# A change to a kernel

A Trainium2 kernel in Tile. Each change is traced through the code before it is run; then its result is given, and at the end why.

## The inputs

The reference program's inputs, by name, type and shape:

~~~text
x: float32 [2, 2048, 512]
ctx_1024: float32 [2, 128, 512]
mask_BxSxS2_ik1: int32 [2, 2048, 128]
L0_xattn_Wq: float32 [512, 1024]
L0_xattn_bq: float32 [1024]
L0_xattn_Wk: float32 [512, 1024]
L0_xattn_bk: float32 [1024]
L0_xattn_Wv: float32 [512, 1024]
L0_xattn_bv: float32 [1024]
L0_xattn_Wo: float32 [1024, 512]
L0_xattn_bo: float32 [512]
L0_xattn_gamma: float32 [512]
L0_xattn_beta: float32 [512]
L1_xattn_Wq: float32 [512, 512]
L1_xattn_Wk: float32 [512, 512]
L1_xattn_Wv: float32 [512, 512]
L1_xattn_Wo: float32 [512, 512]
L1_xattn_bo: float32 [512]
L1_xattn_ln_gamma: float32 [512]
L1_xattn_ln_beta: float32 [512]
~~~

## The kernel

This version passes the check below.

~~~python
import math
from contextlib import ExitStack
import concourse.bass as bass
import concourse.tile as tile
from concourse import mybir
from concourse.masks import make_identity
from concourse._compat import with_exitstack
F32 = mybir.dt.float32
AF = mybir.ActivationFunctionType
ALU = mybir.AluOpType
AX = mybir.AxisListType
PSUM = bass.MemoryType.PSUM
DRAM = bass.MemoryType.DRAM
P = 128
TB = 512
NQ = TB // P
EPS_LN = 1e-5
EPS_SM = 1e-15
@with_exitstack
def two_cross_attentions(
    ctx: ExitStack,
    tc: tile.TileContext,
    x: bass.AP,
    xT: bass.AP,
    cT: bass.AP,
    maskT: bass.AP,
    wq0: bass.AP,
    bq0: bass.AP,
    wk0: bass.AP,
    bk0: bass.AP,
    wv0: bass.AP,
    bv0: bass.AP,
    wo0: bass.AP,
    bo0: bass.AP,
    g0: bass.AP,
    b0: bass.AP,
    g0c: bass.AP,
    b0c: bass.AP,
    wq1: bass.AP,
    wq1n: bass.AP,
    wk1: bass.AP,
    wv1: bass.AP,
    wo1: bass.AP,
    bo1: bass.AP,
    g1: bass.AP,
    b1: bass.AP,
    out: bass.AP,
):
    nc = tc.nc
    B, S, D = x.shape
    K = maskT.shape[1]
    E = wv0.shape[1]
    H = 16
    DK = E // H
    HD = D // H
    assert K == P and DK == 64 and HD == 32
    ND = D // P
    NE = E // P
    NG = H // 4
    SPB = S // TB
    NB = B * SPB
    scaling = 1.0 / math.sqrt(HD)
    def where(t):
        return t // SPB, (t % SPB) * TB
    E_ = mybir.EngineType
    ctx.enter_context(
        tc.manual_schedule(engines={E_.PE, E_.Activation, E_.DVE, E_.Pool, E_.SP})
    )
    const = ctx.enter_context(tc.tile_pool(name="const", bufs=1))
    xs = ctx.enter_context(tc.tile_pool(name="xs", bufs=4))
    dram = ctx.enter_context(tc.tile_pool(name="dram", bufs=1, space=DRAM))
    p_sc = ctx.enter_context(tc.tile_pool(name="p_sc", bufs=1, space=PSUM))
    p_mm = ctx.enter_context(tc.tile_pool(name="p_mm", bufs=2, space=PSUM))
    p_av = ctx.enter_context(tc.tile_pool(name="p_av", bufs=2, space=PSUM))
    def sc_tiles(name, shape):
        return [p_sc.tile([P, *shape], F32, tag=f"sc{n}", name=f"{name}_{n}") for n in range(2)]
    def mm_tile(name):
        return p_mm.tile([P, TB], F32, tag="mm", name=name)
    def av_tile(name):
        return p_av.tile([P, TB], F32, tag="av", name=name)
    ident = const.tile([P, P], F32, tag="ident", name="ident")
    make_identity(nc, ident)
    mhalf = const.tile([P, 1], F32, tag="mhalf", name="mhalf")
    nc.vector.memset(mhalf, -0.5)
    ones = const.tile([P, 32], F32, tag="ones", name="ones")
    nc.vector.memset(ones, 1.0)
    idle = mm_tile("idle")
    for _ in range(6):
        nc.tensor.matmul(idle[:, :P], ident, ident, start=True, stop=True)
    one_row = const.tile([4, P], F32, tag="one_row", name="one_row")
    nc.vector.memset(one_row, 1.0)
    sel = const.tile([P, NG, K], F32, tag="sel", name="sel")
    for g in range(NG):
        for r in range(4):
            rows = slice(32 * r, 32 * (r + 1))
            nc.vector.tensor_scalar(
                sel[rows, g, :], ident[rows, 32 * r + g : 32 * r + g + 1].to_broadcast([32, K]),
                -1.0, None, ALU.mult,
            )
    rel = const.tile([P, 1], F32, tag="rel", name="rel")
    ncs = const.tile([P, NB * NE], F32, tag="ncs", name="ncs")
    k1 = const.tile([P, NG, B * K], F32, tag="k1", name="k1")
    v1 = const.tile([P, B, D], F32, tag="v1", name="v1")
    wide = const.tile([P, 2 * ND, TB], F32, tag="wide", name="wq0")
    wq0s = wide.rearrange("p c m -> p (c m)").rearrange("p (n c m) -> p n c m", n=NG, c=ND)
    def chunks(w):
        return w.rearrange("(c p) m -> p c m", p=P)
    def columns(pool, v, name, queue=nc.sync):
        sb = pool.tile(list(v.shape), F32, tag=name, name=name)
        queue.dma_start(sb, v)
        return sb
    def row(pool, v, name, tag=None):
        sb = pool.tile([P, v.shape[1]], F32, tag=tag or name, name=name)
        nc.sync.dma_start(sb, v.partition_broadcast(P).rearrange("p o m -> p (o m)"))
        return sb
    u_dram = {
        (t, g): dram.tile([P, 2 * TB], F32, tag=f"u_{t}_{g}", name=f"u_{t}_{g}")
        for t in range(NB)
        for g in range(NG)
    }
    top_dram = {
        (t, g): dram.tile([P, 2], F32, tag=f"top_{t}_{g}", name=f"top_{t}_{g}")
        for t in range(NB)
        for g in range(NG)
    }
    rows_dram = [dram.tile([2 * NG, 4, TB], F32, tag=f"rows_{t}", name=f"rows_{t}") for t in range(NB)]
    halves = [range(0, NB // 2), range(NB // 2, NB)]
    den_dram = [
        dram.tile([len(h) * H, TB], F32, tag=f"den_{n}", name=f"den_{n}") for n, h in enumerate(halves)
    ]
    r_dram = [
        dram.tile([len(h) * H, TB], F32, tag=f"r_{n}", name=f"r_{n}") for n, h in enumerate(halves)
    ]
    def den_rows(of, t, g):
        r0 = (t % (NB // 2)) * H + 4 * g
        return of[t // (NB // 2)][r0 : r0 + 4, :]
    fours = ctx.enter_context(tc.tile_pool(name="fours", bufs=4))
    big = ctx.enter_context(tc.tile_pool(name="big", bufs=4))
    eight = ctx.enter_context(tc.tile_pool(name="eight", bufs=8))
    four = ctx.enter_context(tc.tile_pool(name="four", bufs=4))
    uTs, rs, zs, ys, open0 = {}, {}, {}, {}, {}
    def fetch_u(t, g):
        u = big.tile([P, 2, TB], F32, tag="big", name=f"uT_{t}_{g}")
        nc.sync.dma_start(u.rearrange("p j q -> p (j q)"), u_dram[t, g])
        uTs[t, g] = u
    def fetch_r(t, g):
        r = four.tile([P, TB], F32, tag="q", name=f"r_{t}_{g}")
        nc.sync.dma_start(r, den_rows(r_dram, t, g).unsqueeze(1).to_broadcast([4, 32, TB]))
        rs[t, g] = r
    def normalise(t, g):
        u, r = uTs[t, g], rs.pop((t, g))
        nc.gpsimd.tensor_tensor(u, u, r.unsqueeze(1).to_broadcast([P, 2, TB]), ALU.mult)
    def load_residual(t, i):
        b, q0 = where(t)
        z = eight.tile([P, D], F32, tag="z", name=f"z_{t}_{i}")
        nc.sync.dma_start(z, x[b, q0 + i * P : q0 + (i + 1) * P, :])
        zs[t, i] = z
    def residual(t, i):
        nc.gpsimd.tensor_tensor(zs[t, i], zs[t, i], bo0s, ALU.add)
    all_sums = {}
    def sums0(n, pool, tag, bufs):
        all_sums[n] = pool.tile([P, TB], F32, tag=tag, bufs=bufs, name=f"sums0_{n}")
        nc.sync.dma_start(all_sums[n][n * P // 2 : (n + 1) * P // 2, :], den_dram[n])
    def reciprocals0(n):
        rows = slice(n * P // 2, (n + 1) * P // 2)
        sums = all_sums[n][rows, :]
        nc.vector.tensor_scalar(sums, sums, rel[rows, :], None, ALU.add)
        nc.vector.reciprocal(sums, sums)
        nc.sync.dma_start(r_dram[n], sums)
    with tc.tile_pool(name="w1", bufs=1) as w1, tc.tile_pool(name="a2", bufs=2) as a2, tc.tile_pool(
        name="a3", bufs=3
    ) as a3, tc.tile_pool(name="a4", bufs=4) as a4:
        cTs = w1.tile([P, ND, B * K], F32, tag="cT", name="cT")
        first = w1.tile([P, 2 * ND, TB], F32, tag="first", name="wk0")
        wk0s = first.rearrange("p c m -> p (c m)").rearrange("p (n c m) -> p n c m", n=NG, c=ND)
        for c in (slice(0, 2), slice(2, 4)):
            nc.scalar.dma_start(cTs[:, c, :], cT[:, c, :])
            nc.sync.dma_start(wk0s[:, 0, c, :], wk0[:, 0, c, :])
        bk0s = columns(w1, bk0, "bk0", nc.scalar)
        bq0s = columns(w1, bq0, "bq0", nc.scalar)
        def load_x(t):
            b, q0 = where(t)
            pool, tag = (big, "big") if t // 2 % 2 else (xs, "xt")
            tiles = []
            for h in range(2):
                xt = pool.tile([P, 2, TB], F32, tag=tag, name=f"xt_{t}_{h}")
                nc.sync.dma_start(xt, xT[b, q0 // TB, h])
                tiles.append(xt)
            xts[t] = tiles
        def load_mask(t):
            b, q0 = where(t)
            m = a4.tile([P, TB], F32, tag="mask", name=f"mask_{t}")
            nc.gpsimd.dma_start(m, maskT[b, :, q0 : q0 + TB])
            return m
        xts = {}
        load_x(0)
        nc.sync.dma_start(wq0s[:, 0], wq0[:, 0])
        bo1s = row(eight, bo1, "bo1", "z")
        b0s = row(const, b0, "b0")
        nc.gpsimd.tensor_tensor(b0s, b0s, bo1s, ALU.add)
        masks = {0: load_mask(0), 1: load_mask(1)}
        load_x(1)
        wv0s = []
        for c in range(ND):
            w = big.tile([P, 2, TB], F32, tag="big", name=f"wv0_{c}")
            wv0s.append(w.rearrange("p n q -> p (n q)"))
            nc.sync.dma_start(wv0s[c], wv0[c * P : (c + 1) * P, :])
        bv0s = [row(eight, bv0[:, n * TB : (n + 1) * TB], f"bv0_{n}", "z") for n in range(E // TB)]
        for n in range(1, NG):
            nc.sync.dma_start(wk0s[:, n], wk0[:, n])
            nc.sync.dma_start(wq0s[:, n], wq0[:, n])
        k0 = w1.tile([P, NE, B * K], F32, tag="k0", name="k0")
        v0 = w1.tile([P, B, E], F32, tag="v0", name="v0")
        def keys0(e):
            ps = mm_tile(f"psk0_{e}")
            for c in range(ND):
                nc.tensor.matmul(
                    ps[:, : B * K], wk0s[:, e // 2, c, (e % 2) * P : (e % 2 + 1) * P], cTs[:, c, :],
                    start=(c == 0), stop=(c == ND - 1),
                )
            nc.scalar.activation(
                k0[:, e, :], ps[:, : B * K], AF.Identity, bias=bk0s[:, e : e + 1]
            )
        def values0(b, n):
            ps = mm_tile(f"psv0_{b}_{n}")
            at = slice(n * TB, (n + 1) * TB)
            for c in range(ND):
                nc.tensor.matmul(
                    ps, cTs[:, c, b * K : (b + 1) * K], wv0s[c][:, at],
                    start=(c == 0), stop=(c == ND - 1),
                )
            nc.vector.tensor_tensor(v0[:, b, at], ps, bv0s[n], ALU.add)
        s1 = w1.tile([P, NG, 2, P], F32, tag="s1", name="s1")
        s2 = w1.tile([P, NG, 2, P], F32, tag="s2", name="s2")
        s4 = w1.tile([P, NG, 2, P], F32, tag="s4", name="s4")
        db0 = w1.tile([P, NE], F32, tag="db0", name="db0")
        def halves0(g):
            return [
                [wq0s[:, g, 2 * k : 2 * k + 2, m * P : (m + 1) * P] for k in range(2)]
                for m in range(2)
            ]
        def weight_sums(g):
            (a11, a12), (a21, a22) = halves0(g)
            nc.vector.tensor_tensor(s1[:, g], a21, a22, ALU.add)
            nc.vector.tensor_tensor(a21, a11, a21, ALU.subtract)
            nc.vector.tensor_tensor(s2[:, g], s1[:, g], a11, ALU.subtract)
            nc.vector.tensor_tensor(s4[:, g], a12, s2[:, g], ALU.subtract)
        token_sums = {}
        def sums_tile(p, n, c):
            return eight.tile([P, TB], F32, tag="z", name=f"t{n}_{p}_{c}")
        def token_sums_1(p):
            (b11, _), (b12, b22) = xts[2 * p], xts[2 * p + 1]
            for c in range(2):
                t1, t2 = sums_tile(p, 1, c), sums_tile(p, 2, c)
                nc.vector.tensor_tensor(t1, b12[:, c], b11[:, c], ALU.subtract)
                nc.vector.tensor_tensor(t2, b22[:, c], t1, ALU.subtract)
                token_sums[p, c] = t1, t2
        def token_sums_2(p):
            (_, b21), (b12, b22) = xts[2 * p], xts[2 * p + 1]
            for c in range(2):
                t1, t2 = token_sums[p, c]
                nc.vector.tensor_tensor(b12[:, c], b22[:, c], b12[:, c], ALU.subtract)
                t4 = sums_tile(p, 4, c)
                nc.vector.tensor_tensor(t4, b21[:, c], t2, ALU.subtract)
                token_sums[p, c] = t1, t2, t4
        queries = {}
        def queries0(t, e):
            ps = mm_tile(f"psq0_{t}_{e}")
            for c in range(ND):
                nc.tensor.matmul(
                    ps, wq0s[:, e // 2, c, (e % 2) * P : (e % 2 + 1) * P], xts[t][c // 2][:, c % 2, :],
                    start=(c == 0), stop=(c == ND - 1),
                )
            q = four.tile([P, TB], F32, tag="q", name=f"q0_{t}_{e}")
            nc.scalar.activation(q, ps, AF.Identity, bias=bq0s[:, e : e + 1])
            queries[t, e] = q
        def queries_pair(p, g, before):
            a, b = 2 * p, 2 * p + 1
            e0, e1 = 2 * g, 2 * g + 1
            (a11, a12), (a21, a22) = halves0(g)
            (b11, b21), (b12, b22) = xts[a], xts[b]
            t1, t2, t4 = zip(*(token_sums[p, c] for c in range(2)))
            def product(n, w, x, tile_of):
                ps = tile_of(f"ps{n}_{p}_{g}")
                for c in range(2):
                    nc.tensor.matmul(
                        ps, w[:, c, :], x[c] if isinstance(x, tuple) else x[:, c, :],
                        start=(c == 0), stop=(c == 1),
                    )
                return ps
            def q_tile(t, e):
                queries[t, e] = four.tile([P, TB], F32, tag="q", name=f"q0_{t}_{e}")
                return queries[t, e]
            def add(out, ps, sb, bias=None):
                if bias is None:
                    nc.vector.tensor_tensor(out, ps, sb, ALU.add)
                else:
                    nc.vector.scalar_tensor_tensor(
                        out=out, in0=ps, scalar=bias, in1=sb, op0=ALU.add, op1=ALU.add
                    )
            less1 = db0[:, e0 : e0 + 1]
            c11 = q_tile(a, e0)
            ps = product(1, a11, b11, mm_tile)
            nc.scalar.activation(c11, ps, AF.Identity, bias=bq0s[:, e1 : e1 + 1])
            exponentials0(*before[0])
            c12 = q_tile(b, e0)
            add(c12, product(6, s2[:, g], t2, mm_tile), c11)
            c21 = q_tile(a, e1)
            add(c21, product(7, a21, b12, av_tile), c12)
            add(c11, product(2, a12, b21, av_tile), c11, less1)
            exponentials0(*before[1])
            c22 = q_tile(b, e1)
            ps = product(5, s1[:, g], t1, mm_tile)
            add(c22, ps, c21)
            add(c12, ps, c12, less1)
            add(c21, product(4, a22, t4, mm_tile), c21)
            add(c12, product(3, s4[:, g], b22, av_tile), c12)
        tops0, probs0 = {}, {}
        last4 = w1.tile([P, 4], F32, tag="last4", name="last4")
        order = [(2 * p + n, g) for p in range(NB // 2) for g in range(NG) for n in range(2)]
        def scores0(t, g):
            b, _ = where(t)
            st = sc_tiles(f"st_{t}_{g}", [2, TB])
            for n in range(2):
                q = queries.pop((t, 2 * g + n))
                for j in range(2):
                    rows = slice(j * DK, (j + 1) * DK)
                    nc.tensor.matmul(
                        st[n][:, j, :], k0[rows, 2 * g + n, b * K : (b + 1) * K], q[rows, :],
                        start=True, stop=True,
                    )
            pair = fours.tile([P, 2, 2, TB], F32, tag="p1", name=f"sm_{t}_{g}")
            n0 = 2 * (order.index((t, g)) - len(order) + 2)
            if n0 >= 0:
                top = last4[:, n0 : n0 + 2]
            else:
                top = a2.tile([P, 2], F32, tag="top", name=f"top_{t}_{g}")
            for n in range(2):
                sm = pair[:, n]
                nc.vector.tensor_tensor_reduce(
                    out=sm, in0=st[n], in1=masks[t].unsqueeze(1).to_broadcast([P, 2, TB]),
                    scale=1.0, scalar=-3.4028234e38, op0=ALU.mult, op1=ALU.max,
                    accum_out=top[:, n : n + 1],
                )
                probs0[t, 2 * g + n] = sm
            if n0 >= 0:
                return
            nc.sync.dma_start(top_dram[t, g], top)
            every = a2.tile([P, 2 * P], F32, tag="every", name=f"every_{t}_{g}")
            flat = top_dram[t, g].rearrange("p n -> (p n)").unsqueeze(0)
            nc.sync.dma_start(every, flat.to_broadcast([P, 2 * P]))
            tops0[t, g] = every
        def exponentials0(t, g):
            i = t * NE + 2 * g
            if (t, g) in tops0:
                top = a2.tile([P, 2], F32, tag="whole", name=f"whole_{t}_{g}")
                every = tops0.pop((t, g)).rearrange("p (q n) -> p n q", n=2)
                nc.vector.tensor_reduce(top, every, AX.X, ALU.max)
                nc.vector.tensor_scalar_mul(ncs[:, i : i + 2], top, -1.0)
            for n in range(2):
                s = probs0[t, 2 * g + n]
                nc.scalar.activation(s, s, AF.Exp, bias=ncs[:, i + n : i + n + 1])
                nc.gpsimd.tensor_tensor(
                    s, s, masks[t].unsqueeze(1).to_broadcast([P, 2, TB]), ALU.mult
                )
        def attend0(t, g):
            b, _ = where(t)
            p = [probs0[t, 2 * g + j // 2][:, j % 2, :] for j in range(4)]
            ps = av_tile(f"den0_{t}_{g}")
            for j in range(4):
                nc.tensor.matmul(ps[32 * j : 32 * (j + 1), :], ones, p[j], start=True, stop=True)
            den = a4.tile([P, TB], F32, tag="den", name=f"dens0_{t}_{g}")
            nc.scalar.copy(den, ps)
            u = a3.tile([P, 2, TB], F32, tag="u", name=f"u0_{t}_{g}")
            for half in range(2):
                ps = av_tile(f"psu0_{t}_{g}_{half}")
                for j in range(4):
                    d = (4 * g + j) * DK + half * 32
                    nc.tensor.matmul(
                        ps[32 * j : 32 * (j + 1), :], v0[:, b, d : d + 32], p[j],
                        start=True, stop=True,
                    )
                nc.scalar.copy(u[:, half, :], ps)
            nc.sync.dma_start(
                den_rows(den_dram, t, g), den.rearrange("(j n) q -> j n q", n=32)[:, 0, :]
            )
            nc.sync.dma_start(u_dram[t, g], u.rearrange("p j q -> p (j q)"))
        bo0s, g0s = row(const, bo0, "bo0"), row(const, g0, "g0")
        g1s, b1s = row(const, g1, "g1"), row(const, b1, "b1")
        b0cs = columns(const, b0c, "b0c")
        g0cs = columns(const, g0c, "g0c")
        wo0s = []
        def load_wo0():
            for n in range(NE // 2):
                w = xs.tile([P, 2, TB], F32, tag="xt", name=f"wo0_{n}")
                nc.sync.dma_start(w, chunks(wo0)[:, 2 * n : 2 * n + 2, :])
                wo0s.append(w)
        nc.vector.tensor_tensor(db0[:, :-1], bq0s[:, :-1], bq0s[:, 1:], ALU.subtract)
        for i in range(len(order) // 2):
            p, g = i // NG, i % NG
            steps0 = order[2 * i : 2 * i + 2]
            if g == (2 if p == 0 else 1) and p + 1 < NB // 2:
                for t in (2 * p + 2, 2 * p + 3):
                    load_x(t)
                    masks[t] = load_mask(t)
            if p == 0:
                for e in (2 * g, 2 * g + 1):
                    keys0(e)
            if i == 1:
                for n in range(E // TB):
                    values0(1, n)
            if i == 4:
                w = w1.tile([P, 2 * ND, TB], F32, tag="first", name="wkv1")
                wk1s, wv1s = w[:, :ND, :], w[:, ND:, :]
                nc.sync.dma_start(wk1s, chunks(wk1))
                nc.sync.dma_start(wv1s, chunks(wv1))
            if i == 12:
                sums0(0, w1, "sums0", 1)
            if i == 13:
                load_wo0()
            if i == 0:
                queries0(0, 0)
                queries0(0, 1)
            else:
                queries_pair(p, g, order[2 * i - 2 : 2 * i])
            if i == len(order) // 2 - 1:
                for n in range(NG):
                    fetch_u(0, n)
            scores0(*steps0[0])
            if i == 0:
                queries0(1, 0)
                queries0(1, 1)
                weight_sums(1)
            else:
                attend0(*order[2 * i - 2])
            if i == 0:
                token_sums_1(0)
            elif g == NG - 1 and p + 1 < NB // 2:
                token_sums_1(p + 1)
            scores0(*steps0[1])
            if i == 0:
                for n in range(E // TB):
                    values0(0, n)
                token_sums_2(0)
                weight_sums(2)
            elif i < len(order) // 2 - 1:
                attend0(*order[2 * i - 1])
            if g == NG - 1 and p + 1 < NB // 2:
                token_sums_2(p + 1)
            if i in (1, 2):
                weight_sums((3, 0)[i - 1])
        wq1s, wo1s = wide[:, :ND, :], wide[:, ND:, :]
        def values1(b):
            ps = mm_tile(f"psv1_{b}")
            for c in range(ND):
                nc.tensor.matmul(
                    ps, cTs[:, c, b * K : (b + 1) * K], wv1s[:, c, :],
                    start=(c == 0), stop=(c == ND - 1),
                )
            nc.scalar.copy(v1[:, b, :], ps)
        def keys1(g):
            ps = mm_tile(f"psk1_{g}")
            for c in range(ND):
                nc.tensor.matmul(
                    ps[:, : B * K], wk1s[:, c, g * P : (g + 1) * P], cTs[:, c, :],
                    start=(c == 0), stop=(c == ND - 1),
                )
            nc.scalar.copy(k1[:, g, :], ps[:, : B * K])
        two_ncs = w1.tile([P, NB * NE, 2], F32, tag="two_ncs", name="two_ncs")
        nM = w1.tile([P, 1], F32, tag="nM", name="nM")
        for i in range(NQ):
            load_residual(0, i)
        attend0(*order[-3])
        residual(0, 0)
        tr = av_tile("trtop")
        nc.tensor.transpose(tr[:4, :P], last4, ident)
        last = w1.tile([4, 1], F32, tag="last", name="last")
        nc.vector.tensor_reduce(last, tr[:4, :P], AX.X, ALU.max)
        diag = w1.tile([4, 4], F32, tag="diag", name="diag")
        nc.vector.tensor_scalar(diag, ident[:4, :4], last, -1.0, ALU.mult, ALU.mult)
        keys1(0)
        ps = av_tile("whole")
        nc.tensor.matmul(ps[:, :4], one_row, diag, start=True, stop=True)
        for n in range(2):
            t, g = order[n - 2]
            at = t * NE + 2 * g
            nc.vector.tensor_copy(ncs[:, at : at + 2], ps[:, 2 * n : 2 * n + 2])
        nc.vector.tensor_copy(two_ncs, ncs.unsqueeze(2).to_broadcast([P, NB * NE, 2]))
        nc.vector.tensor_reduce(nM, ncs, AX.X, ALU.min)
        exponentials0(*order[-2])
        keys1(1)
        trc = av_tile("trc")
        nc.tensor.transpose(trc[:, :P], two_ncs.rearrange("p i j -> p (i j)"), ident)
        nc.vector.tensor_scalar(rel, trc[:, 0:1], nM, 80.0, ALU.subtract, ALU.min)
        nc.scalar.activation(rel, rel, AF.Exp)
        nc.vector.tensor_scalar_mul(rel, rel, EPS_SM)
        keys1(2)
        exponentials0(*order[-1])
        reciprocals0(0)
        for g in range(NG):
            fetch_r(0, g)
            normalise(0, g)
        keys1(3)
        nc.sync.dma_start(wq1s, chunks(wq1))
        residual(0, 1)
        values1(0)
        attend0(*order[-2])
        values1(1)
        attend0(*order[-1])
        residual(0, 2)
        residual(0, 3)
    two = ctx.enter_context(tc.tile_pool(name="two", bufs=2))
    three = ctx.enter_context(tc.tile_pool(name="three", bufs=3))
    one = ctx.enter_context(tc.tile_pool(name="one", bufs=1))
    late = ctx.enter_context(tc.tile_pool(name="late", bufs=12))
    small = ctx.enter_context(tc.tile_pool(name="small", bufs=8))
    def statistics(z, name, scaled=True):
        bn = small.tile([P, 6], F32, tag="bn", name=f"bn{name}")
        nc.vector.bn_stats(bn, z)
        mv = small.tile([P, 2], F32, tag="mv", name=f"mv{name}")
        nc.vector.bn_aggr(mv, bn)
        rstd = small.tile([P, 1], F32, tag="rstd", name=f"rstd{name}")
        nc.vector.tensor_scalar_add(rstd, mv[:, 1:2], EPS_LN)
        nc.gpsimd.tensor_tensor(rstd, rstd, mhalf, ALU.pow)
        if not scaled:
            return rstd, mv[:, 0:1]
        shift = small.tile([P, 1], F32, tag="shift", name=f"shift{name}")
        nc.vector.tensor_scalar_mul(shift, mv[:, 0:1], -1.0)
        nc.gpsimd.tensor_tensor(shift, shift, rstd, ALU.mult)
        return rstd, shift
    def project0(t, i, half):
        if half == 0:
            open0[t, i] = (av_tile if t == 0 and i < 2 else mm_tile)(f"pso0_{t}_{i}")
        ps = open0[t, i]
        for n in range(4 * half, 4 * half + 4):
            nc.tensor.matmul(
                ps, uTs[t, n // 2][:, n % 2, i * P : (i + 1) * P], wo0s[n // 2][:, n % 2, :],
                start=(n == 0), stop=(n == NE - 1),
            )
    def rest0(t, i):
        z = zs[t, i]
        nc.vector.tensor_tensor(z, open0.pop((t, i)), z, ALU.add)
    def moments0(t, i):
        z = zs[t, i]
        zs[t, i] = z, statistics(z, f"0_{t}_{i}")
    def norm0(t, i):
        z, (rstd, shift) = zs[t, i]
        nc.scalar.activation(z, z, AF.Identity, bias=shift, scale=rstd)
        y = late.tile([P, D], F32, tag="y", name=f"y_{t}_{i}")
        nc.gpsimd.tensor_tensor(y, z, g0s, ALU.mult)
        nc.gpsimd.tensor_tensor(y, y, b0s, ALU.add)
        zs[t, i], ys[t, i] = z, y
    yTs, q1s = {}, {}
    def turn(t, half):
        if half == 0:
            yTs[t] = one.tile([P, ND, TB], F32, tag="yT", name=f"yT_{t}")
        rows = range(2 * half, 2 * half + 2)
        at = slice(rows[0] * P, (rows[-1] + 1) * P)
        for c in range(ND):
            tr = (mm_tile if c % 2 else av_tile)(f"tr_{t}_{c}_{half}")
            for i in rows:
                z = zs[t, i]
                nc.tensor.transpose(tr[:, i * P : (i + 1) * P], z[:, c * P : (c + 1) * P], ident)
            if half == 1 and c % 2:
                nc.vector.tensor_scalar(
                    yTs[t][:, c, at], tr[:, at], g0cs[:, c : c + 1], b0cs[:, c : c + 1],
                    ALU.mult, ALU.add,
                )
            else:
                nc.scalar.activation(
                    yTs[t][:, c, at], tr[:, at], AF.Identity,
                    bias=b0cs[:, c : c + 1], scale=g0cs[:, c : c + 1],
                )
    turned = {}
    def turn_whole(t):
        yTs[t] = one.tile([P, ND, TB], F32, tag="yT", name=f"yT_{t}")
        turned[t] = sc_tiles(f"tr_{t}", [2, TB])
        for c in range(ND):
            tr = turned[t][c // 2][:, c % 2, :]
            for i in range(NQ):
                nc.tensor.transpose(
                    tr[:, i * P : (i + 1) * P], zs[t, i][:, c * P : (c + 1) * P], ident
                )
            nc.scalar.activation(yTs[t][:, c, :], tr, AF.Copy, scale=g0cs[:, c : c + 1])
    tsums = {}
    LO, HI = slice(0, TB // 2), slice(TB // 2, TB)
    def sums_of_turned(t, part):
        yT, trs = yTs[t], turned[t]
        if part == 0:
            tsums[t] = [
                one.tile([P, 2, TB // 2], F32, tag=f"ts{n}", name=f"ts{n}_{t}") for n in (1, 2, 4)
            ]
        t1, t2, t4 = tsums[t]
        def less(out, k, c, at, sb):
            nc.vector.scalar_tensor_tensor(
                out=out, in0=trs[k][:, c, at], scalar=g0cs[:, 2 * k + c : 2 * k + c + 1], in1=sb,
                op0=ALU.mult, op1=ALU.subtract,
            )
        if part == 0:
            for c in range(2):
                less(t1[:, c], 0, c, HI, yT[:, c, LO])
            return
        for c in range(2):
            less(t2[:, c], 1, c, HI, t1[:, c])
        for c in range(2):
            less(yT[:, c, HI], 1, c, HI, yT[:, c, HI])
        for c in range(2):
            less(t4[:, c], 1, c, LO, t2[:, c])
    def bias_of_queries1():
        w = one.tile([P, NG, D], F32, tag="ctx", name="wq1n")
        nc.sync.dma_start(w, chunks(wq1n))
        beta = late.tile([P, D], F32, tag="y", name="beta")
        nc.sync.dma_start(beta, b0.partition_broadcast(P).rearrange("p o m -> p (o m)"))
        bias_parts.extend((w, beta))
    bias_parts = []
    bq1 = one.tile([P, NG], F32, tag="bq1", name="bq1")
    db1 = one.tile([P, 2], F32, tag="db1", name="db1")
    def bias_sums1():
        w, beta = bias_parts
        for g in range(NG):
            nc.vector.tensor_tensor(w[:, g, :], w[:, g, :], beta, ALU.mult)
        nc.vector.tensor_reduce(bq1, w, AX.X, ALU.add)
        nc.vector.tensor_tensor(db1, bq1[:, :2], bq1[:, 2:], ALU.subtract)
    def halves1():
        return [
            [wq1s[:, 2 * k : 2 * k + 2, m * TB // 2 : (m + 1) * TB // 2] for k in range(2)]
            for m in range(2)
        ]
    w1s = [one.tile([P, 2, TB // 2], F32, tag=f"ws{n}", name=f"ws{n}") for n in (1, 2, 4)]
    def weight_sums1(part):
        (a11, a12), (a21, a22) = halves1()
        s1, s2, s4 = w1s
        if part == 0:
            nc.vector.tensor_tensor(s1, a21, a22, ALU.add)
            nc.vector.tensor_tensor(s2, s1, a11, ALU.subtract)
            nc.vector.tensor_tensor(s4, a12, s2, ALU.subtract)
        else:
            nc.vector.tensor_tensor(a21, a11, a21, ALU.subtract)
    products = {}
    def product1(t, n):
        (a11, a12), (a21, a22) = halves1()
        s1, s2, s4 = w1s
        t1, t2, t4 = tsums[t]
        yT = yTs[t]
        w, y = {
            1: (a11, yT[:, :2, LO]), 2: (a12, yT[:, 2:, LO]), 3: (s4, yT[:, 2:, HI]), 4: (a22, t4),
            5: (s1, t1), 6: (s2, t2), 7: (a21, yT[:, :2, HI]),
        }[n]
        ps = (av_tile if n == 2 else mm_tile)(f"psq1_{t}_{n}").rearrange("p (m q) -> p m q", m=2)
        for m in range(2):
            for c in range(2):
                nc.tensor.matmul(
                    ps[:, m, :], w[:, c, m * P : (m + 1) * P], y[:, c, :],
                    start=(c == 0), stop=(c == 1),
                )
        products[t, n] = ps
        if n == 1:
            q1s[t] = two.tile([P, NG, TB], F32, tag="q1", name=f"q1_{t}")
            for m in range(2):
                nc.scalar.activation(
                    q1s[t][:, m, LO], ps[:, m, :], AF.Identity, bias=bq1[:, 2 + m : 3 + m]
                )
    def add1(t, n):
        q, ps = q1s[t], products.pop((t, n))
        c11, c12, c21, c22 = q[:, :2, LO], q[:, :2, HI], q[:, 2:, LO], q[:, 2:, HI]
        def biased(out, sb):
            for m in range(2):
                nc.vector.scalar_tensor_tensor(
                    out=out[:, m], in0=ps[:, m, :], scalar=db1[:, m : m + 1], in1=sb[:, m],
                    op0=ALU.add, op1=ALU.add,
                )
        if n == 2:
            biased(c11, c11)
        elif n == 5:
            nc.vector.tensor_tensor(c22, ps, c21, ALU.add)
            biased(c12, c12)
        else:
            out, sb = {6: (c12, c11), 7: (c21, c12), 4: (c21, c21), 3: (c12, c12)}[n]
            nc.vector.tensor_tensor(out, ps, sb, ALU.add)
    def queries1(t, g, half):
        if g == 0 and half == 0:
            q1s[t] = two.tile([P, NG, TB], F32, tag="q1", name=f"q1_{t}")
        at = slice(half * TB // 2, (half + 1) * TB // 2)
        ps = mm_tile(f"psq1_{t}_{g}_{half}")
        for c in range(ND):
            nc.tensor.matmul(
                ps[:, at], wq1s[:, c, g * P : (g + 1) * P], yTs[t][:, c, at],
                start=(c == 0), stop=(c == ND - 1),
            )
        nc.scalar.copy(q1s[t][:, g, at], ps[:, at])
    def maxima(t, g):
        b, _ = where(t)
        ps = sc_tiles(f"mx_{t}_{g}", [2, NQ, K])
        for i in range(NQ):
            for r in range(4):
                rows = slice(32 * r, 32 * (r + 1))
                nc.tensor.matmul(
                    ps[r // 2][:, r % 2, i, :], q1s[t][rows, g, i * P : (i + 1) * P],
                    k1[rows, g, b * K : (b + 1) * K], start=True, stop=True,
                )
        to = tops.rearrange("p i (r n) -> p r i n", n=32)[:, :, :, g : g + 1]
        to = to.rearrange("p r i o -> p r (i o)")
        nc.vector.tensor_reduce(to[:, 2:], ps[1], AX.X, ALU.max)
        if t == NB - 1:
            nc.vector.tensor_reduce(to[:, :2], ps[0], AX.X, ALU.max)
            return
        e = fours.tile([P, 4, NQ, K], F32, tag="p1", name=f"e_{t}_{g}")
        less = three.tile([P, 2, NQ], F32, tag="less", name=f"less_{t}_{g}")
        nc.vector.tensor_scalar_mul(less, to[:, 2:, :], -scaling)
        for r in range(2, 4):
            for i in range(NQ):
                nc.scalar.activation(
                    e[:, r, i, :], ps[1][:, r - 2, i, :], AF.Exp, bias=less[:, r - 2, i : i + 1],
                    scale=scaling,
                )
        nc.vector.tensor_reduce(to[:, :2], ps[0], AX.X, ALU.max)
        nc.vector.tensor_tensor(
            e[:, :2], ps[0], to[:, :2, :].unsqueeze(3).to_broadcast([P, 2, NQ, K]), ALU.subtract
        )
        nc.scalar.activation(e[:, :2], e[:, :2], AF.Exp, scale=scaling)
        open_x[t, g] = e
    def sums1(t, g):
        to = sums.rearrange("p i r n -> p r i n")[:, :, :, g : g + 1]
        nc.vector.tensor_reduce(
            to.rearrange("p r i o -> p r (i o)"), open_x.pop((t, g)), AX.X, ALU.add
        )
    tTs, probs1, open_x = {}, {}, {}
    def shares1(t):
        share = tops.rearrange("p i (r n) -> p i r n", n=32)[:, :, :, NG : 2 * NG]
        nc.vector.reciprocal(share, sums)
    def turn_maxima(t):
        tr = av_tile(f"trm_{t}")
        for i in range(NQ):
            nc.tensor.transpose(tr[:, i * P : (i + 1) * P], tops[:, i, :], ident)
        tT = one.tile([P, TB], F32, tag="tT", name=f"tT_{t}")
        nc.vector.tensor_copy(tT, tr)
        tTs[t] = tT
        if t == NB - 1:
            return
        for r in range(4):
            nc.sync.dma_start(rows_dram[t][:, r, :], tT[32 * r : 32 * r + 2 * NG, :])
        for g in range(NG):
            p1 = fours.tile([P, 2, 2, TB], F32, tag="p1", name=f"p1_{t}_{g}").rearrange("p a b q -> p (a b) q")
            nc.sync.dma_start(p1, rows_dram[t][g].unsqueeze(0).to_broadcast([P, 4, TB]))
            probs1[t, g] = p1
        for g in range(NG):
            fetch_r1(t, g)
    def fetch_r1(t, g):
        r = three.tile([P, TB], F32, tag="r1", bufs=4, name=f"r1_{t}_{g}")
        nc.sync.dma_start(r, rows_dram[t][NG + g].unsqueeze(1).to_broadcast([4, 32, TB]))
        dens1[t, g] = r
    ctxs, dens1 = {}, {}
    def scores1(t, g):
        b, _ = where(t)
        last = t == NB - 1
        ps = sc_tiles(f"s1_{t}_{g}", [2, TB])
        for r in range(4):
            rows = slice(32 * r, 32 * (r + 1))
            nc.tensor.matmul(
                ps[r // 2][:, r % 2, :], k1[rows, g, b * K : (b + 1) * K], q1s[t][rows, g, :],
                start=True, stop=not last,
            )
        if last:
            for r in range(4):
                rows = slice(32 * r, 32 * (r + 1))
                nc.tensor.matmul(
                    ps[r // 2][:, r % 2, :], sel[rows, g, :], tTs[t][rows, :], start=False, stop=True
                )
            p1 = fours.tile([P, 2, 2, TB], F32, tag="p1", name=f"p1_{t}_{g}")
            p1 = p1.rearrange("p a b q -> p (a b) q")
        else:
            p1 = probs1[t, g]
        for n in range(2):
            at = slice(2 * n, 2 * n + 2)
            if last:
                nc.scalar.activation(p1[:, at], ps[n], AF.Exp, scale=scaling)
            else:
                nc.vector.tensor_tensor(p1[:, at], ps[n], p1[:, at], ALU.subtract)
        probs1[t, g] = p1
    def exponentials1(t, g):
        p1 = probs1[t, g]
        nc.scalar.activation(p1, p1, AF.Exp, scale=scaling)
    def attend1(t, g):
        b, _ = where(t)
        p1 = probs1.pop((t, g))
        if g == 0:
            if t == NB - 2:
                tiles = [big.tile([P, 2, TB], F32, tag="big", name=f"ctx_{t}_{n}") for n in range(2)]
            else:
                tile_ = one.tile([P, NG, TB], F32, tag="ctx", name=f"ctx_{t}")
                tiles = [tile_[:, :2], tile_[:, 2:]]
            ctxs[t] = [tiles[n // 2][:, n % 2, :] for n in range(NG)]
        if t == NB - 1:
            ps = av_tile(f"den1_{t}_{g}")
            for r in range(4):
                nc.tensor.matmul(
                    ps[32 * r : 32 * (r + 1), :], ones, p1[:, r, :], start=True, stop=True
                )
            den = three.tile([P, TB], F32, tag="r1", bufs=4, name=f"dens1_{t}_{g}")
            nc.scalar.copy(den, ps)
            dens1[t, g] = den
        ps = av_tile(f"u1_{t}_{g}")
        for r in range(4):
            h = 4 * g + r
            nc.tensor.matmul(
                ps[32 * r : 32 * (r + 1), :], v1[:, b, h * HD : (h + 1) * HD], p1[:, r, :],
                start=True, stop=True,
            )
        if t == NB - 1:
            nc.scalar.copy(ctxs[t][g], ps)
            return
        nc.vector.tensor_tensor(ctxs[t][g], ps, dens1.pop((t, g)), ALU.mult)
    def divide1(t, g):
        den = dens1.pop((t, g))
        nc.vector.reciprocal(den, den)
        nc.vector.tensor_tensor(ctxs[t][g], ctxs[t][g], den, ALU.mult)
    open1 = {}
    def project1(t, i, part=None):
        if part != 1:
            open1[t, i] = (av_tile if part == 0 and i > 1 and t == NB - 1 else mm_tile)(f"pso1_{t}_{i}")
        ps = open1[t, i]
        gs = range(NG) if part is None else range(2 * part, 2 * part + 2)
        for g in gs:
            nc.tensor.matmul(
                ps, ctxs[t][g][:, i * P : (i + 1) * P], wo1s[:, g, :],
                start=(g == 0), stop=(g == NG - 1),
            )
    def rest1(t, i):
        y = ys[t, i]
        nc.vector.tensor_tensor(y, open1.pop((t, i)), y, ALU.add)
    def moments1(t, i, scaled=True):
        y = ys[t, i]
        ys[t, i] = y, statistics(y, f"1_{t}_{i}", scaled)
    def whiten1(t, i):
        y, (rstd, shift) = ys[t, i]
        nc.scalar.activation(y, y, AF.Identity, bias=shift, scale=rstd)
    def gamma1(t, i):
        nc.gpsimd.tensor_tensor(ys[t, i][0], ys[t, i][0], g1s, ALU.mult)
    def beta1(t, i):
        nc.gpsimd.tensor_tensor(ys[t, i][0], ys[t, i][0], b1s, ALU.add)
    def norm1(t, i):
        whiten1(t, i)
        gamma1(t, i)
        beta1(t, i)
    def norm1_vector(t, i):
        (y, (rstd, mean)), ps = ys[t, i], open1.pop((t, i))
        nc.vector.scalar_tensor_tensor(
            out=ps, in0=ps, scalar=mean, in1=g1s, op0=ALU.subtract, op1=ALU.mult
        )
        nc.vector.scalar_tensor_tensor(out=y, in0=ps, scalar=rstd, in1=b1s, op0=ALU.mult, op1=ALU.add)
    def store(t, i):
        b, q0 = where(t)
        nc.sync.dma_start(out[b, q0 + i * P : q0 + (i + 1) * P, :], ys.pop((t, i))[0])
    X, M, S, V, E, Y, O, W = maxima, turn_maxima, scores1, attend1, project1, rest1, norm1, store
    U, G, F, A, D0, J, K0, I = (
        sums1, shares1, load_residual, fetch_r, reciprocals0, rest0, moments0, moments1
    )
    C, P1, L, N, R, Pr, Z, T, Q = divide1, exponentials1, fetch_u, normalise, residual, project0, norm0, turn, queries1
    BL, BS, WS = (lambda _: bias_of_queries1()), (lambda _: bias_sums1()), (lambda _, part: weight_sums1(part))
    TW, TS, PQ, AQ = turn_whole, sums_of_turned, product1, add1
    def steps(t):
        n, f, l = t + 1, t + 2, t - 1
        if n == NB:
            return [
                (X, t, 0), (V, l, 3), (W, l - 1, 3), (X, t, 1), (E, l, 0), (Y, l, 0), (I, l, 0), (X, t, 2),
                (E, l, 1), (Y, l, 1), (I, l, 1), (O, l, 0), (X, t, 3), (E, l, 2), (Y, l, 2), (I, l, 2),
                (O, l, 1), (W, l, 0), (M, t), (E, l, 3, 0), (O, l, 2), (W, l, 1), (S, t, 0), (E, l, 3, 1), (Y, l, 3),
                (I, l, 3), (O, l, 3), (W, l, 2), (S, t, 1), (V, t, 0), (C, t, 0), (S, t, 2), (V, t, 1),
                (C, t, 1), (W, l, 3), (S, t, 3), (V, t, 2), (C, t, 2), (V, t, 3), (C, t, 3),
            ]
        loads = [(F, f, 0), (F, f, 1), (F, f, 2), (F, f, 3), (A, f, 0), (A, f, 1), (A, f, 2), (A, f, 3)]
        fetches = [(L, f, 0), (L, f, 1), (L, f, 2), (L, f, 3)]
        if t == -1:
            return [
                (Pr, n, 0, 0), *loads, (Pr, n, 1, 0), (Pr, n, 2, 0), (Pr, n, 3, 0), *fetches[:2],
                (Pr, n, 0, 1), (J, n, 0), (K0, n, 0), (R, f, 0), (R, f, 1), (Pr, n, 1, 1), (J, n, 1), (K0, n, 1),
                (Z, n, 0), (Pr, n, 2, 1), (J, n, 2), (K0, n, 2), (Z, n, 1), (N, f, 0), (Pr, n, 3, 1), (J, n, 3),
                (K0, n, 3), *fetches[2:], (T, n, 0), (Z, n, 2), (N, f, 1), (Q, n, 0, 0), (Z, n, 3),
                (Q, n, 1, 0), (Q, n, 2, 0), (Q, n, 3, 0), (T, n, 1), (D0, 1), (N, f, 2), (N, f, 3),
                (Q, n, 0, 1), (Q, n, 1, 1), (Q, n, 2, 1), (Q, n, 3, 1), (X, n, 0), (BL, n), (Pr, f, 0, 0),
                (Pr, f, 0, 1), (U, n, 0), (R, f, 2), (R, f, 3),
            ]
        if t == 0:
            return [
                (X, t, 1), (J, n, 0), (K0, n, 0), *loads, (Pr, n, 1, 0), (Z, n, 0), (Pr, n, 1, 1), (U, t, 1), (BS, n),
                (X, t, 2), (J, n, 1), (K0, n, 1), (Pr, n, 2, 0), (Z, n, 1), (Pr, n, 2, 1), (U, t, 2), (WS, n, 0), (X, t, 3),
                (J, n, 2), (Pr, n, 3, 0), (Pr, n, 3, 1), (J, n, 3), *fetches, (U, t, 3), (G, t),
                (K0, n, 2), (K0, n, 3), (T, n, 0), (Z, n, 2), (Q, n, 0, 0), (M, t), (Z, n, 3), (Q, n, 1, 0),
                (Q, n, 2, 0), (Q, n, 3, 0), (T, n, 1), (N, f, 0), (Q, n, 0, 1), (Q, n, 1, 1), (S, t, 0),
                (P1, t, 0), (N, f, 1), (R, f, 0), (Q, n, 2, 1), (S, t, 1), (P1, t, 1), (V, t, 0), (N, f, 2),
                (Pr, f, 0, 0), (S, t, 2), (P1, t, 2), (V, t, 1), (N, f, 3), (Pr, f, 0, 1), (S, t, 3),
                (P1, t, 3), (V, t, 2), (Q, n, 3, 1), (WS, n, 1), (R, f, 1), (R, f, 2),
            ]
        start = [
            (X, t, 0), (J, n, 0), (K0, n, 0), *loads, *([(V, l, 3)] if t == 1 else []), (Pr, n, 1, 0), (Z, n, 0),
            *([(R, n, 2)] if t > 1 else []), (Pr, n, 1, 1), (U, t, 0), (X, t, 1), (J, n, 1), (K0, n, 1),
            (Pr, n, 2, 0), (Z, n, 1), (R, n, 3), (Pr, n, 2, 1), (U, t, 1), (X, t, 2), (J, n, 2), (K0, n, 2),
            (Pr, n, 3, 0), (Z, n, 2), (Pr, n, 3, 1), (U, t, 2), (J, n, 3), *fetches, (X, t, 3), (K0, n, 3),
            (E, l, 0), (Y, l, 0), (U, t, 3), (G, t), (Z, n, 3), (E, l, 1), (Y, l, 1), (I, l, 0), (I, l, 1),
        ]
        if n == NB - 1:
            return start + [
                (E, l, 2), (O, l, 0), (M, t), (TW, n), (Y, l, 2), (I, l, 2), (TS, n, 0), (PQ, n, 1), (O, l, 1),
                (PQ, n, 2), (TS, n, 1), (O, l, 2), (PQ, n, 6), (S, t, 0), (P1, t, 0), (AQ, n, 6), (AQ, n, 2),
                (W, l, 0), (PQ, n, 7), (PQ, n, 5), (AQ, n, 7), (S, t, 1), (P1, t, 1), (V, t, 0), (AQ, n, 5),
                (W, l, 1), (PQ, n, 4), (PQ, n, 3), (S, t, 2), (P1, t, 2), (AQ, n, 4), (AQ, n, 3), (V, t, 1), (W, l, 2),
                (E, l, 3, 0), (S, t, 3), (P1, t, 3), (E, l, 3, 1), (Y, l, 3), (V, t, 2), (I, l, 3), (O, l, 3),
            ]
        return start + [
            (N, f, 0), (E, l, 2), (O, l, 0), (M, t), (TW, n), (Y, l, 2), (I, l, 2), (N, f, 1), (E, l, 3),
            (TS, n, 0), (TS, n, 1), (Y, l, 3), (I, l, 3), (PQ, n, 1), (O, l, 1), (PQ, n, 2), (O, l, 2), (N, f, 2),
            (S, t, 0), (P1, t, 0), (PQ, n, 6), (PQ, n, 7), (AQ, n, 6), (AQ, n, 2), (AQ, n, 7), (N, f, 3),
            (S, t, 1), (P1, t, 1), (V, t, 0), (O, l, 3), (R, f, 0), (W, l, 0), (PQ, n, 5), (PQ, n, 4), (AQ, n, 5),
            (AQ, n, 4), (S, t, 2), (P1, t, 2), (V, t, 1), (W, l, 1), (PQ, n, 3), (AQ, n, 3), (Pr, f, 0, 0), (S, t, 3),
            (P1, t, 3), (V, t, 2), (W, l, 2), (Pr, f, 0, 1), (V, t, 3), (W, l, 3), (R, f, 1),
        ]
    def go(steps):
        for step, of, *rest in steps:
            if 0 <= of < NB:
                step(of, *rest)
    tops = one.tile([P, NQ, P], F32, tag="tops", name="tops")
    nc.gpsimd.memset(tops, 0.0)
    sums = one.tile([P, NQ, 4, NG], F32, tag="sums", name="sums")
    sums0(1, three, "r1", 4)
    for t in range(-1, NB):
        go(steps(t))
        if t == -1:
            nc.sync.dma_start(wo1s, chunks(wo1))
    t = NB - 1
    for i in range(NQ):
        project1(t, i, 0)
    for i in range(NQ):
        project1(t, i, 1)
        if i < 2:
            rest1(t, i)
            moments1(t, i)
            whiten1(t, i)
        else:
            ps = open1[t, i]
            nc.vector.tensor_tensor(ps, ps, ys[t, i], ALU.add)
            ys[t, i] = ys[t, i], statistics(ps, f"1_{t}_{i}", False)
        if i == 1:
            gamma1(t, 0)
        if i == 2:
            beta1(t, 0)
    gamma1(t, 1)
    beta1(t, 1)
    for i in (0, 2, 3, 1):
        if i > 1:
            norm1_vector(t, i)
        store(t, i)
def kernel(**inputs):
    import numpy as np
    import concourse.bacc as bacc
    from concourse.bass_utils import run_bass_kernel_spmd
    a = {k: np.asarray(v) for k, v in inputs.items()}
    x, cx, mask = a["x"], a["ctx_1024"], a["mask_BxSxS2_ik1"]
    def columns(v):
        return v.reshape(-1, P).T
    def fours(w):
        return w.reshape(w.shape[0] // P, P, -1, 2 * P).transpose(1, 2, 0, 3)
    wo0 = a["L0_xattn_Wo"]
    laid = {
        "x": x,
        "xT": x.reshape(x.shape[0], -1, TB, 2, 2, P).transpose(0, 1, 3, 5, 4, 2),
        "cT": cx.reshape(-1, cx.shape[-1] // P, P).transpose(2, 1, 0),
        "maskT": mask.transpose(0, 2, 1),
        "wq0": fours(a["L0_xattn_Wq"]),
        "bq0": columns(a["L0_xattn_bq"]),
        "wk0": fours(a["L0_xattn_Wk"]),
        "bk0": columns(a["L0_xattn_bk"]),
        "wv0": a["L0_xattn_Wv"],
        "bv0": a["L0_xattn_bv"][None],
        "wo0": wo0.reshape(4, 4, 2, 32, -1).transpose(0, 2, 1, 3, 4).reshape(wo0.shape),
        "bo0": a["L0_xattn_bo"][None],
        "g0": a["L0_xattn_gamma"][None],
        "b0": a["L0_xattn_beta"][None],
        "g0c": columns(a["L0_xattn_gamma"]),
        "b0c": columns(a["L0_xattn_beta"]),
        "wq1": a["L1_xattn_Wq"].T,
        "wq1n": a["L1_xattn_Wq"],
        "wk1": a["L1_xattn_Wk"].T,
        "wv1": a["L1_xattn_Wv"].T,
        "wo1": a["L1_xattn_Wo"].T,
        "bo1": a["L1_xattn_bo"][None],
        "g1": a["L1_xattn_ln_gamma"][None],
        "b1": a["L1_xattn_ln_beta"][None],
    }
    nc = bacc.Bacc("TRN2", target_bir_lowering=False, num_devices=1)
    arrays, args = {}, []
    for name, v in laid.items():
        v = np.ascontiguousarray(v)
        arrays[f"in_{name}_dram"] = v
        args.append(
            nc.dram_tensor(f"in_{name}_dram", v.shape, mybir.dt.from_np(v.dtype), kind="ExternalInput").ap()
        )
    res = nc.dram_tensor("out_0_dram", x.shape, F32, kind="ExternalOutput").ap()
    with tile.TileContext(nc) as tc:
        two_cross_attentions(tc, *args, res)
    r = run_bass_kernel_spmd(nc, [arrays], core_ids=[0])
    return r.results[0]["out_0_dram"]
~~~

## The check

Each version is built for the chip and then run in the instruction-level simulator with its race detector on. The run must end, and the outputs must be finite and agree with the reference within bounds. A version can fail by a data race, a semaphore race, a deadlock, NaN or inf, wrong values, a read of memory that it has not written, or a refusal by the build. The simulator fills memory that was never written with NaN and refuses most reads of bytes that still belong to an earlier tile. Tile gives a tile its slot at its first write; tiles of one tag take their slots in the order in which the code first writes them, while other ready work may be reordered; a deadlock over slots is found when the kernel is built.

## Change 1, to the kernel above

~~~diff
--- before.py
+++ after.py
@@ -575,13 +575,18 @@
     def turn_whole(t):
         yTs[t] = one.tile([P, ND, TB], F32, tag="yT", name=f"yT_{t}")
         turned[t] = sc_tiles(f"tr_{t}", [2, TB])
-        for c in range(ND):
-            tr = turned[t][c // 2][:, c % 2, :]
-            for i in range(NQ):
-                nc.tensor.transpose(
-                    tr[:, i * P : (i + 1) * P], zs[t, i][:, c * P : (c + 1) * P], ident
-                )
-            nc.scalar.activation(yTs[t][:, c, :], tr, AF.Copy, scale=g0cs[:, c : c + 1])
+        for k, pair in enumerate(turned[t]):
+            for c in range(2):
+                for i in range(NQ):
+                    nc.tensor.transpose(
+                        pair[:, c, i * P : (i + 1) * P],
+                        zs[t, i][:, (2 * k + c) * P : (2 * k + c + 1) * P], ident,
+                    )
+            for c in range(2):
+                at = 2 * k + c
+                nc.scalar.activation(
+                    yTs[t][:, at, :], pair[:, c, :], AF.Copy, scale=g0cs[:, at : at + 1]
+                )
     tsums = {}
     LO, HI = slice(0, TB // 2), slice(TB // 2, TB)
     def sums_of_turned(t, part):
@@ -615,12 +620,15 @@
     bias_parts = []
     bq1 = one.tile([P, NG], F32, tag="bq1", name="bq1")
     db1 = one.tile([P, 2], F32, tag="db1", name="db1")
-    def bias_sums1():
+    def bias_products1():
         w, beta = bias_parts
         for g in range(NG):
-            nc.vector.tensor_tensor(w[:, g, :], w[:, g, :], beta, ALU.mult)
-        nc.vector.tensor_reduce(bq1, w, AX.X, ALU.add)
-        nc.vector.tensor_tensor(db1, bq1[:, :2], bq1[:, 2:], ALU.subtract)
+            nc.gpsimd.tensor_tensor(w[:, g, :], w[:, g, :], beta, ALU.mult)
+    def bias_sum1(g):
+        w, _ = bias_parts
+        nc.scalar.activation(w[:, g, :], w[:, g, :], AF.Copy, accum_out=bq1[:, g : g + 1])
+        if g == NG - 1:
+            nc.gpsimd.tensor_tensor(db1, bq1[:, :2], bq1[:, 2:], ALU.subtract)
     def halves1():
         return [
             [wq1s[:, 2 * k : 2 * k + 2, m * TB // 2 : (m + 1) * TB // 2] for k in range(2)]
@@ -631,11 +639,11 @@
         (a11, a12), (a21, a22) = halves1()
         s1, s2, s4 = w1s
         if part == 0:
-            nc.vector.tensor_tensor(s1, a21, a22, ALU.add)
-            nc.vector.tensor_tensor(s2, s1, a11, ALU.subtract)
-            nc.vector.tensor_tensor(s4, a12, s2, ALU.subtract)
+            nc.gpsimd.tensor_tensor(s1, a21, a22, ALU.add)
+            nc.gpsimd.tensor_tensor(s2, s1, a11, ALU.subtract)
+            nc.gpsimd.tensor_tensor(s4, a12, s2, ALU.subtract)
         else:
-            nc.vector.tensor_tensor(a21, a11, a21, ALU.subtract)
+            nc.gpsimd.tensor_tensor(a21, a11, a21, ALU.subtract)
     products = {}
     def product1(t, n):
         (a11, a12), (a21, a22) = halves1()
@@ -856,7 +864,8 @@
         sums1, shares1, load_residual, fetch_r, reciprocals0, rest0, moments0, moments1
     )
     C, P1, L, N, R, Pr, Z, T, Q = divide1, exponentials1, fetch_u, normalise, residual, project0, norm0, turn, queries1
-    BL, BS, WS = (lambda _: bias_of_queries1()), (lambda _: bias_sums1()), (lambda _, part: weight_sums1(part))
+    BL, BP, BS = (lambda _: bias_of_queries1()), (lambda _: bias_products1()), (lambda _, g: bias_sum1(g))
+    WS = lambda _, part: weight_sums1(part)
     TW, TS, PQ, AQ = turn_whole, sums_of_turned, product1, add1
     def steps(t):
         n, f, l = t + 1, t + 2, t - 1
@@ -882,14 +891,14 @@
             ]
         if t == 0:
             return [
-                (X, t, 1), (J, n, 0), (K0, n, 0), *loads, (Pr, n, 1, 0), (Z, n, 0), (Pr, n, 1, 1), (U, t, 1), (BS, n),
-                (X, t, 2), (J, n, 1), (K0, n, 1), (Pr, n, 2, 0), (Z, n, 1), (Pr, n, 2, 1), (U, t, 2), (WS, n, 0), (X, t, 3),
+                (X, t, 1), (J, n, 0), (K0, n, 0), *loads, (WS, n, 0), (Pr, n, 1, 0), (Z, n, 0), (BP, n), (Pr, n, 1, 1), (U, t, 1),
+                (X, t, 2), (J, n, 1), (K0, n, 1), (Pr, n, 2, 0), (Z, n, 1), (Pr, n, 2, 1), (U, t, 2), (X, t, 3),
                 (J, n, 2), (Pr, n, 3, 0), (Pr, n, 3, 1), (J, n, 3), *fetches, (U, t, 3), (G, t),
                 (K0, n, 2), (K0, n, 3), (T, n, 0), (Z, n, 2), (Q, n, 0, 0), (M, t), (Z, n, 3), (Q, n, 1, 0),
-                (Q, n, 2, 0), (Q, n, 3, 0), (T, n, 1), (N, f, 0), (Q, n, 0, 1), (Q, n, 1, 1), (S, t, 0),
-                (P1, t, 0), (N, f, 1), (R, f, 0), (Q, n, 2, 1), (S, t, 1), (P1, t, 1), (V, t, 0), (N, f, 2),
+                (Q, n, 2, 0), (Q, n, 3, 0), (T, n, 1), (N, f, 0), (Q, n, 0, 1), (Q, n, 1, 1), (BS, n, 0), (BS, n, 1), (S, t, 0),
+                (BS, n, 2), (P1, t, 0), (BS, n, 3), (N, f, 1), (R, f, 0), (Q, n, 2, 1), (S, t, 1), (P1, t, 1), (V, t, 0), (N, f, 2),
                 (Pr, f, 0, 0), (S, t, 2), (P1, t, 2), (V, t, 1), (N, f, 3), (Pr, f, 0, 1), (S, t, 3),
-                (P1, t, 3), (V, t, 2), (Q, n, 3, 1), (WS, n, 1), (R, f, 1), (R, f, 2),
+                (P1, t, 3), (V, t, 2), (Q, n, 3, 1), (R, f, 1), (R, f, 2), (WS, n, 1),
             ]
         start = [
             (X, t, 0), (J, n, 0), (K0, n, 0), *loads, *([(V, l, 3)] if t == 1 else []), (Pr, n, 1, 0), (Z, n, 0),
@@ -901,9 +910,9 @@
         if n == NB - 1:
             return start + [
                 (E, l, 2), (O, l, 0), (M, t), (TW, n), (Y, l, 2), (I, l, 2), (TS, n, 0), (PQ, n, 1), (O, l, 1),
-                (PQ, n, 2), (TS, n, 1), (O, l, 2), (PQ, n, 6), (S, t, 0), (P1, t, 0), (AQ, n, 6), (AQ, n, 2),
-                (W, l, 0), (PQ, n, 7), (PQ, n, 5), (AQ, n, 7), (S, t, 1), (P1, t, 1), (V, t, 0), (AQ, n, 5),
-                (W, l, 1), (PQ, n, 4), (PQ, n, 3), (S, t, 2), (P1, t, 2), (AQ, n, 4), (AQ, n, 3), (V, t, 1), (W, l, 2),
+                (PQ, n, 2), (TS, n, 1), (O, l, 2), (PQ, n, 6), (AQ, n, 6), (S, t, 0), (P1, t, 0), (W, l, 0), (PQ, n, 7),
+                (AQ, n, 7), (PQ, n, 5), (AQ, n, 5), (S, t, 1), (P1, t, 1), (V, t, 0), (W, l, 1), (PQ, n, 4), (AQ, n, 4),
+                (AQ, n, 2), (PQ, n, 3), (S, t, 2), (P1, t, 2), (AQ, n, 3), (V, t, 1), (W, l, 2),
                 (E, l, 3, 0), (S, t, 3), (P1, t, 3), (E, l, 3, 1), (Y, l, 3), (V, t, 2), (I, l, 3), (O, l, 3),
             ]
         return start + [
~~~

### Trace

1. Hunks in order.
 - `turn_whole`: all eight transposes of one two-bank tile are issued before its two ACT copies; it touches tags `sc0`, `sc1` and `yT`.
 - `bias_sums1` is split. `bias_products1` multiplies on Pool; `bias_sum1(g)` sums on ACT into `bq1[:, g]`, with `db1` on Pool. The tiles are `w` (tag `ctx`), `beta` (tag `y`), `bq1` and `db1`.
 - `weight_sums1`: four operations move from DVE to Pool; tiles `ws1`, `ws2`, `ws4` and the `wide` slice `wq1s`.
 - Names: `BP` is new, `BS` takes `g`, and `WS` becomes its own lambda.
 - `t == 0` list: `WS 0` moves earlier, `BP` follows `Z n 0`, `BS 0..3` stand around `S 0` and `P1 0`, and `WS 1` goes last.
 - `n == NB - 1` list: the `AQ` calls are reordered, so that `AQ 2` comes after `AQ 4`.

2. `turn_whole`, indices. For k=0, c=0,1 the source columns are 0:128 and 128:256; for k=1 they are 256:384 and 384:512. The old c=0..3 gave `turned[c // 2][:, c % 2]` with the same columns. `at = 2 * k + c` runs 0..3, as the old `yT` index and `g0cs` column did. Each `pair[:, c, :]` is 512 fp32 = 2 KiB, one bank, and the four transposes fill 128-column pieces of it. Could a later transpose into bank c=1 upset c=0? Different banks have separate bits, and nothing accumulates. ACT copies bank 0 only after the PE has written both; while ACT reads pair 0, the PE writes pair 1, another tile in other banks. The indices agree.

3. Slots of `sc0` and `sc1`. `turned[n]` is last read by `TS n 1`. In both lists `TS n 1` precedes `S t 0`, the next user of the tags, as it did before. No wait is turned round.

4. `bias_products1`, operands. `nc.gpsimd.tensor_tensor(w[:, g, :], w[:, g, :], beta, ALU.mult)` has [128, 512] fp32 operands, all in SBUF: `w` is from `one` and `beta` from `late`. Pool's ban on PSUM is not touched. Both tiles are written by DMAs in `bias_of_queries1` at t=-1 (`BL, n` with n=0), and `bias_parts.extend` runs then, so `w, beta = bias_parts` unpacks two at t=0. `BP, n` passes n=1 through `go`, one argument to `lambda _`.

5. Does `beta` hold a `y` slot too long? Tag `y` has 12 slots. First writes are y_0_0..3, beta, y_1_0..3, y_2_0..2, which makes 12. The thirteenth write, y_2_3, comes at t=1. `beta` is free after `BP` in t=0, and y_0_0 is stored only at t=1 or later. The `y_2_3` write is at `(Z, n, 3)` in t=1, on Pool, after `BP` on that queue, so beta's slot is available. `BP` depends only on two DMAs, neither of which waits for a later y.

6. `bias_sum1`: `nc.scalar.activation(w[:, g, :], w[:, g, :], AF.Copy, accum_out=bq1[:, g : g + 1])`. ACTIVATE can give an accumulator output which, the Trainium skill's page on ScalarE activation tables says, adds the fp32 results along the free dimension. For g=0, 512 products go to one [128, 1] value, the same sum as `tensor_reduce` over X; g=1 and g=3 write columns 1 and 3. Does the output start from old bytes of `bq1`, never written? The described accumulator is the engine's, not the destination column. How the builder resets it is not printed; `P1 0` between `BS 2` and `BS 3` has no accumulator output. This remains a small unknown. Copy sits in every table set, and the kernel already uses `AF.Copy` with a scale.

7. Readers of `bq1` and `db1`. `product1` with n==1 reads `bq1[:, 2 + m : 3 + m]`; `add1` reads `db1`. `PQ` first appears at t=1, for n=2. At t=-1 and t=0 `turn` and `queries1` are used, which read neither. `BS n 3` at t=0 writes the last column and then `db1` on Pool from columns 0:2 and 2:4, all four written by then. The cross-engine read ACT→Pool is a tile dependency, so it gets a semaphore.

8. Does the ACT sum come before the `ctx` slot is retaken? `one` has one slot. The next `ctx` tile is `ctx_0`, made by `attend1(0, 0)`, first written by DVE. `(V, t, 0)` stands after `(BS, n, 3)` in the list, so the DVE write waits for the last ACT access of `w`. Is there a cycle? DVE waits for ACT `BS 3`; ACT must first pass `P1 0 0`, which needs DVE's subtractions of `S 0 0`, earlier on DVE. Pool's `db1` waits for that ACT work; the Pool work after it is `N f 1`, `R f 0` and so on, and neither `P1 0 0` nor `S 0 0` needs those. `BS 0` needs `BP` on Pool, which is far earlier. No cycle.

9. `weight_sums1(0)` on Pool: `s1 = a21 + a22`, `s2 = s1 - a11`, `s4 = a12 - s2`. Shapes are [128, 2, 256], all SBUF. The Trainium skill's GPSIMD page warns that consecutive Pool instructions do not order different Q7 cores. Here `s1[p]` is read at the same partition p, so each core reads only what it wrote itself. `wq1s` was loaded by `nc.sync.dma_start(wq1s, chunks(wq1))` inside the first block and already read by `queries1` at t=-1. `WS 0` being earlier reads unchanged weights, since `WS 1` is later.

10. `weight_sums1(1)` overwrites a21, which `queries1(1, ...)` needs intact. a21 is chunks 0,1, columns 256:512, read for g=2 and 3. The last such read is `(Q, n, 3, 1)`, still before `(WS, n, 1)`. Pool waits for the PE; that PE work follows `V 0 2`, whose inputs lie earlier on DVE and ACT. The next Pool work, `pow` in `K0` at t=1, is only delayed. `PQ n 7` reads the new a21 on the PE afterwards, a tracked dependency.

11. Last list, arithmetic. Product 1 puts c11 = P1+bias. `AQ 6`: c12 = P6 + c11, before `AQ 2` changes c11, as needed. `AQ 7`: c21 = P7 + c12. `AQ 5`: c22 = P5 + c21, then c12 += P5 + db1. `AQ 4`: c21 += P4, after c22 has read c21. `AQ 2`: c11 += P2 + db1, which nobody between reads. `AQ 3`: c12 += P3. The four results are the old ones.

12. Last list, PSUM slots. `mm` has two: P1=a, P6=b, P7=a (after ACT's read of P1), P5=b (after `AQ 6`), P4=a (after `AQ 7`), P3=b (after `AQ 5`). All the releases are listed earlier. `av` has two: trm, then P2, then `u1_t_0` from `V t 0`, then `u1_t_1` from `V t 1`. P2 is now held across `V t 0`; that tile takes trm's slot, whose DVE copy is done in `M`. Both the DVE read of `u1_t_0` in `V t 0` and `AQ 2` stand before `V t 1`, so that tile finds a slot. On DVE, `S t 2` comes before `AQ 3`; PE `PQ 3` comes before `S t 2`, so neither waits backwards. Nothing deadlocks.

13. Names: `BP` shadows nothing, and the `BS` entries carry g. `WS` takes `(_, part)`. All are bound before `steps` is called.

14. Weighing: no fault was found. The riskiest new access is the accumulator write into `bq1`, read at t=1; `(BS, n, 3)` in the t=0 list closes it, with the slot closed by `(V, t, 0)` coming after. The remaining doubt is the unseen reset of the accumulator. The forecast is that it passes.

Verdict before the run: it passes the check (chance of passing: 88 in 100).

### Result

The version passed the check. It also gave the right result on a Trainium2 chip.

## Why change 1 passed

A near version deadlocked:

~~~text
DeadlockException: Deadlock detected!
Tile ctx_0_3054 (needed by I-3060, InstTensorTensor from kernel.py::820) is waiting for a slot of tag 'ctx' of pool 'one' (bufs=1); all of that tag's slots are held by wq1n_2690.
Tile uT_3_0_3312 (needed by I-3313, InstDMACopy from kernel.py::144) is waiting for a slot of tag 'big' of pool 'big' (bufs=4); all of that tag's slots are held by uT_2_0_2890, uT_2_1_2892, uT_2_2_2894, uT_2_3_2896.
Tile s1_0_3_0_3088 (needed by I-3090, InstMatmult from kernel.py::767) is waiting for a slot of tag 'sc0' of pool 'p_sc' (bufs=1); all of that tag's slots are held by s1_0_2_0_3067.
[cut]
~~~

From that version to this one:

~~~diff
--- before.py
+++ after.py
@@ -896,8 +896,8 @@
                 (J, n, 2), (Pr, n, 3, 0), (Pr, n, 3, 1), (J, n, 3), *fetches, (U, t, 3), (G, t),
                 (K0, n, 2), (K0, n, 3), (T, n, 0), (Z, n, 2), (Q, n, 0, 0), (M, t), (Z, n, 3), (Q, n, 1, 0),
-                (Q, n, 2, 0), (Q, n, 3, 0), (T, n, 1), (N, f, 0), (Q, n, 0, 1), (Q, n, 1, 1), (S, t, 0),
-                (P1, t, 0), (BS, n, 0), (N, f, 1), (R, f, 0), (Q, n, 2, 1), (S, t, 1), (P1, t, 1), (BS, n, 1), (V, t, 0), (N, f, 2),
-                (Pr, f, 0, 0), (S, t, 2), (P1, t, 2), (BS, n, 2), (V, t, 1), (N, f, 3), (Pr, f, 0, 1), (S, t, 3),
-                (P1, t, 3), (BS, n, 3), (V, t, 2), (Q, n, 3, 1), (R, f, 1), (R, f, 2), (WS, n, 1),
+                (Q, n, 2, 0), (Q, n, 3, 0), (T, n, 1), (N, f, 0), (Q, n, 0, 1), (Q, n, 1, 1), (BS, n, 0), (BS, n, 1), (S, t, 0),
+                (BS, n, 2), (P1, t, 0), (BS, n, 3), (N, f, 1), (R, f, 0), (Q, n, 2, 1), (S, t, 1), (P1, t, 1), (V, t, 0), (N, f, 2),
+                (Pr, f, 0, 0), (S, t, 2), (P1, t, 2), (V, t, 1), (N, f, 3), (Pr, f, 0, 1), (S, t, 3),
+                (P1, t, 3), (V, t, 2), (Q, n, 3, 1), (R, f, 1), (R, f, 2), (WS, n, 1),
             ]
         start = [
~~~

The easiest place to break was the `ctx` slot. Pool `one` has one buffer, and tag `ctx` is shared by `wq1n`, loaded in `bias_of_queries1`, and by `ctx_0`, which `attend1(0, 0)` makes and first writes in its `tensor_tensor` with `ALU.mult`. The change moves the last accesses of `wq1n` to `bias_sum1`, so the slot is safe here if all four calls precede `(V, t, 0)` in the `t == 0` list. Here they do: `(BS, n, 0), (BS, n, 1), (S, t, 0)`, then `(BS, n, 2), (P1, t, 0), (BS, n, 3)`, and `(V, t, 0)` only after `(P1, t, 1)`.

The near version had `(BS, n, 2)` and `(BS, n, 3)` after `(V, t, 0)`. Its message says `ctx_0_3054` waits for a slot "held by wq1n_2690". Likely the circle is this: the DVE write of `ctx_0` waits for `BS 3` on ACT; ahead of it on ACT stands `P1 t 2`, which needs the DVE subtraction of `S t 2`, queued behind that write. The message lists waiting tiles, not this chain. That a slot is granted at first write and freed after the old tile's accesses is the statement of the check together with the message. The old `(BS, n)` also stood before `(V, t, 0)`.

The trace in hindsight. The forecast was right. Step 8 decided it: it named the one `ctx` slot, the order of `BS 3` and `V 0`, and the absence of a circle. Step 5 counts rightly in "y_2_0..2, which makes 12. The thirteenth write, y_2_3": `(Z, n, 0)` to `(Z, n, 3)` for n=1 give y_1_0..3, so 4 + 1 + 4 + 3 is 12 and y_2_3 is indeed thirteenth; that count holds. Step 2 says that ACT copies bank 0 only after the PE has written both, which the printed code does not show, since dependencies are kept per bank; nothing rests on it. Step 6 was in doubt too. Step 6 rested on an unprinted reset of the accumulator; the right result settles that for this kernel, in the simulator and on the chip.

To carry over. When the last read of a tile in a one-buffer tag is split and moved to another engine, check that every piece stands in the schedule before the first write of the tag's next tile, or at least that no piece queues behind work that needs something queued behind that write.
